# A change to a kernel

A Trainium2 kernel in Tile for eight cores. Each change is traced through the code before it is run; then its result is given, and at the end why.

## The inputs

From the reference program:

~~~python
kernel_name = 'mk_adj_resnorm_d1_adj_r2_b3974e'
_drawn_inputs = setup_float32
def setup_float32(seed: int=0):
    np.random.seed(seed)
    _w = jnp.asarray
    def _rec_inputs():
        import jax
        import jax.numpy as jnp
        _gk = jax.random.key(0)
        x = -0.0002928 + 1 * jax.random.normal(jax.random.fold_in(_gk, 1), (2048, 512), jnp.float32)
        _w = (1.0 + jnp.arange(2048, dtype=jnp.float32)) ** (-0.5)
        _w = _w / _w.mean()
        _pij = jnp.clip(0.00195312 * _w[:, None] * _w[None, :], 0.0, 1.0)
        _a = jax.random.uniform(jax.random.fold_in(_gk, 2), (2048, 2048)) < _pij
        _af = _a.astype(jnp.float32)
        adj = _af
        return (x, adj)
    x, adj = _rec_inputs()
    def _L0_gnn_setup():
        import jax, jax.numpy as jnp
        import numpy as np
        N = 2048
        D_IN = 512
        H = 16
        DH = D_IN // H
        ALPHA = 0.2
        MASK_VAL = -65500.0
        key = jax.random.key(0)
        ks = jax.random.split(key, 7)
        x = jax.random.normal(ks[0], (N, D_IN), dtype=jnp.float32)
        adj = jax.random.randint(ks[1], (N, N), 0, 2).astype(jnp.float32)
        s = 1.0 / np.sqrt(D_IN)
        W_seq = jax.random.normal(ks[2], (D_IN, D_IN), dtype=jnp.float32) * s
        a1 = jax.random.normal(ks[3], (DH,), dtype=jnp.float32) / np.sqrt(DH)
        a2 = jax.random.normal(ks[4], (DH,), dtype=jnp.float32) / np.sqrt(DH)
        W_out = jax.random.normal(ks[5], (D_IN, D_IN), dtype=jnp.float32) * s
        b_out = jax.random.normal(ks[6], (D_IN,), dtype=jnp.float32) * 0.01
        return {'x': x, 'adj': adj, 'W_seq': W_seq, 'a1': a1, 'a2': a2, 'W_out': W_out, 'b_out': b_out}
    _L0_gnn_all = _L0_gnn_setup()
    _L0_gnn_in = {k: v for k, v in _L0_gnn_all.items() if k in ('W_seq', 'a1', 'a2', 'W_out', 'b_out')}
    del _L0_gnn_all
    return {'x': x, 'adj': adj, 'L0_gnn_W_seq': _L0_gnn_in['W_seq'], 'L0_gnn_a1': _L0_gnn_in['a1'], 'L0_gnn_a2': _L0_gnn_in['a2'], 'L0_gnn_W_out': _L0_gnn_in['W_out'], 'L0_gnn_b_out': _L0_gnn_in['b_out']}
def setup_float32(seed=0):
    import zlib
    import numpy as np
    out = dict(_drawn_inputs(seed))
    spreads = {}
    factors = {'L0_gnn_b_out': 7.183}
    for name, (base, spread) in spreads.items():
        noise = np.random.default_rng([zlib.crc32(name.encode()), seed]).standard_normal(out[name].shape)
        drawn = base * np.exp(spread * noise) if base else spread * noise
        out[name] = jnp.asarray(drawn.astype(out[name].dtype))
    for name, factor in factors.items():
        out[name] = (out[name] * factor).astype(out[name].dtype)
    return out
def setup_inputs():
    return {k: jnp.asarray(v).astype(jnp.bfloat16) for k, v in setup_float32(0).items()}
~~~

## The kernel

This version passes the check below.

~~~python
import contextlib
import concourse.bass as bass
import concourse.tile as tile
from concourse import mybir
from concourse.libnrt import PhysicalAddress, get_dma_mask_from_physical, logical_to_physical_core_id
from concourse.masks import make_identity
A = mybir.AluOpType
ACT = mybir.ActivationFunctionType
AX = mybir.AxisListType
ET = mybir.EngineType
BF = mybir.dt.bfloat16
F32 = mybir.dt.float32
G8 = [list(range(8))]
NJ = 16
NI = 16
W33 = 33
BANKS = ((0, 6), (6, 11), (11, 16))
NACT = (0, 0, 2, 0, 2, 0, 2, 2, 0, 2, 2, 0, 2, 2, 0, 0)
SAFE = 20.0
HALVES = (0, 1, 2, 3, 5)
def bank(it):
    b = 0 if it < 6 else 1 if it < 11 else 2
    return b, it - BANKS[b][0]
def input_shard_spec():
    return {"L0_gnn_W_seq": (None, ("core_a", "core_b", "hbm"))}
def exact_attention(tc, xT, w, waf, wa, ident, adj, hid):
    nc = tc.nc
    with (
        tc.sbuf_pool(name="xone", bufs=1) as op,
        tc.sbuf_pool(name="xrow", bufs=2) as rp,
        tc.psum_pool(name="xps", bufs=2) as ps,
    ):
        lo = op.tile([128, 4, 4], BF, name="lo")
        for q in range(2):
            nc.vector.tensor_tensor(out=lo[:, :, q * 2:q * 2 + 2], in0=waf[:, q].rearrange("p (k h) -> p k h", h=2),
                                    in1=wa[:, :, q * 2:q * 2 + 2], op=A.subtract)
        parts = [(v, k) for v in (wa, lo) for k in range(4)]
        zero = op.tile([128, 128], BF, name="zero")
        nc.vector.memset(zero[:], 0.0)
        V = op.tile([128, NJ, 64], BF, name="V")
        s2 = op.tile([128, 2, 2048], F32, name="s2")
        s1 = op.tile([128, NI, 2], F32, name="s1")
        with tc.For_i(0, NJ, 1) as c:
            rows = bass.ds(c * 128, 128)
            pv = ps.tile([128, 512], F32, name="a")
            for k in range(4):
                nc.tensor.matmul(pv[:, 0:64], xT[:, k, rows], w[:, k, :], start=(k == 0), stop=(k == 3))
            nc.vector.tensor_copy(out=V[:, bass.ds(c, 1), :].rearrange("p c d -> p (c d)"), in_=pv[:, 0:64])
            sc = ps.tile([128, 512], F32, name="b")
            for n, (v, k) in enumerate(parts):
                nc.tensor.matmul(sc[:, 0:2], xT[:, k, rows], v[:, k, 0:2], start=(n == 0), stop=(n == 7))
            nc.vector.tensor_copy(out=s1[:, bass.ds(c, 1), :].rearrange("p c h -> p (c h)"), in_=sc[:, 0:2])
        for h in range(2):
            with tc.For_i(0, 2048, 512) as q:
                cols = bass.ds(q, 512)
                sc = ps.tile([128, 512], F32, name="a")
                for n, (v, k) in enumerate(parts):
                    nc.tensor.matmul(sc[:], v[:, k, 2 + h:3 + h].to_broadcast([128, 128]), xT[:, k, cols],
                                     start=(n == 0), stop=(n == 7))
                nc.vector.tensor_copy(out=s2[:, h, cols], in_=sc[:])
        with tc.For_i(0, NI, 1) as it, tc.For_i(0, 2, 1) as h:
            arow = rp.tile([128, 2048], BF, name="arow")
            nc.sync.dma_start(out=arow[:], in_=adj[bass.ds(it * 128, 128), :])
            z = rp.tile([128, 2048], F32, name="z")
            m = rp.tile([128, 4], F32, name="m")
            nc.vector.tensor_copy(out=m[:, 3:4], in_=s1[:, bass.ds(it, 1), bass.ds(h, 1)].rearrange("p c h -> p (c h)"))
            nc.vector.tensor_scalar(out=z[:], in0=s2[:, bass.ds(h, 1), :].rearrange("p h i -> p (h i)"),
                                    scalar1=m[:, 3:4], scalar2=None, op0=A.add)
            nc.vector.scalar_tensor_tensor(out=z[:], in0=z[:], scalar=0.2, in1=z[:], op0=A.mult, op1=A.max)
            nb = rp.tile([128, 2048], F32, name="nb")
            nc.vector.tensor_scalar(out=nb[:], in0=arow[:], scalar1=-1.0, scalar2=65500.0, op0=A.add, op1=A.mult)
            nc.vector.tensor_tensor(out=z[:], in0=z[:], in1=nb[:], op=A.add)
            nc.vector.tensor_reduce(out=m[:, 0:1], in_=z[:], axis=AX.X, op=A.max)
            nc.vector.tensor_scalar(out=m[:, 0:1], in0=m[:, 0:1], scalar1=-1.0, scalar2=None, op0=A.mult)
            P = rp.tile([128, 2048], BF, name="P")
            nc.scalar.activation(out=P[:], in_=z[:], func=ACT.Exp, bias=m[:, 0:1], scale=1.0, accum_out=m[:, 1:2])
            nc.vector.reciprocal(out=m[:, 2:3], in_=m[:, 1:2])
            o = ps.tile([128, 512], F32, name="b")
            nc.tensor.matmul(o[:, 0:32], zero[:], V[:, 0, 0:32], start=True, stop=False, skip_group_check=True)
            with tc.For_i(0, NJ, 1) as c:
                pt = ps.tile([128, 128], BF, name="c")
                nc.tensor.transpose(pt[:], P[:, bass.ds(c * 128, 128)], ident[:])
                PT = rp.tile([128, 128], BF, name="PT")
                nc.vector.tensor_copy(out=PT[:], in_=pt[:])
                nc.tensor.matmul(o[:, 0:32], PT[:], V[:, bass.ds(c, 1), bass.ds(h * 32, 32)].rearrange("p c d -> p (c d)"),
                                 start=False, stop=False, skip_group_check=True)
            nc.vector.tensor_scalar(out=hid[:, bass.ds(it, 1), bass.ds(h * 32, 32)].rearrange("p i d -> p (i d)"),
                                    in0=o[:, 0:32], scalar1=m[:, 2:3], scalar2=None, op0=A.mult)
def kernel(tc, ins, outs):
    nc = tc.nc
    x, adj = ins["x"], ins["adj"]
    out = outs[0]
    with (
        tc.sbuf_pool(name="const", bufs=1) as cp,
        tc.sbuf_pool(name="keep", bufs=1) as kp,
    ):
        w = cp.tile([128, 4, 64], BF, name="w")
        nc.scalar.dma_start(out=w[:], in_=ins["L0_gnn_W_seq"].rearrange("(k p) c -> p k c", p=128))
        a12 = cp.tile([128, 2, 32], BF, name="a12")
        nc.scalar.dma_start(out=a12[:, 0, :], in_=ins["L0_gnn_a1"][:].partition_broadcast(128))
        nc.scalar.dma_start(out=a12[:, 1, :], in_=ins["L0_gnn_a2"][:].partition_broadcast(128))
        nc.scalar.preload_act_table_set("natural_log_exp_and_others")
        wo = kp.tile([128, 4, 512], BF, name="wo")
        bo = cp.tile([1, 512], BF, name="bo")
        xn = kp.tile([128, 2, 512], BF, name="xn")
        hid = kp.tile([128, NI, 64], BF, name="hid")
        hall = kp.tile([128, 2, 8, 64], BF, name="hall")
        ones = cp.tile([128, 256], BF, name="ones")
        nc.vector.memset(ones[:], 1.0)
        ident = cp.tile([128, 128], BF, name="ident")
        make_identity(nc, ident[:])
        eps = cp.tile([128, 1], F32, name="eps")
        nc.gpsimd.memset(eps[:], 1e-5)
        with contextlib.ExitStack() as attention:
            bp = attention.enter_context(tc.sbuf_pool(name="big", bufs=1))
            main = contextlib.ExitStack()
            mpool = main.enter_context(tc.sbuf_pool(name="mm", bufs=6))
            ppool = main.enter_context(tc.sbuf_pool(name="pm", bufs=4))
            wk = main.enter_context(tc.psum_pool(name="work", bufs=2))
            xT = bp.tile([128, 4, 2048], BF, name="xT")
            aT = bp.tile([128, NJ, 2048], BF, name="aT")
            aO = bp.tile([128, NJ, 256], BF, name="aO")
            ih_ = [slice(0, 1024), slice(1024, 2048)]
            for k in range(0, 4, 2):
                nc.sync.dma_start_transpose(xT[:, k:k + 2, ih_[0]], x[ih_[0], k * 128:(k + 2) * 128])
            nc.sync.dma_start_transpose(aT[:, 0:2, ih_[0]], adj[ih_[0], 0:256])
            for k in range(0, 4, 2):
                nc.sync.dma_start_transpose(xT[:, k:k + 2, ih_[1]], x[ih_[1], k * 128:(k + 2) * 128])
            nc.sync.dma_start_transpose(aT[:, 0:2, ih_[1]], adj[ih_[1], 0:256])
            pid = nc.sync.partition_id()
            for c in range(2, NJ, 2):
                nc.sync.dma_start_transpose(aT[:, c:c + 2, :], adj[:, c * 128:(c + 2) * 128])
                if c == 10:
                    nc.sync.dma_start_transpose(aO[:], adj[bass.ds(pid * 256, 256), :])
            nc.sync.dma_start(out=wo[:], in_=ins["L0_gnn_W_out"].rearrange("(k p) c -> p k c", p=128))
            nc.sync.dma_start(out=bo[:], in_=ins["L0_gnn_b_out"][None, :])
            nc.sync.dma_start(out=xn[:], in_=x[bass.ds(pid * 256, 256), :].rearrange("(g p) f -> p g f", p=128))
            wa = cp.tile([128, 4, 4], BF, name="wa")
            prod = cp.tile([128, 2, 8, 32], F32, name="prod")
            waf = cp.tile([128, 2, 8], F32, name="waf")
            wv = w[:].rearrange("p k (h d) -> p (k h) d", d=32)
            for s in range(2):
                eng = nc.vector if s == 0 else nc.gpsimd
                eng.tensor_tensor(
                    out=prod[:, s], in0=wv, in1=a12[:, s, None, :].to_broadcast([128, 8, 32]), op=A.mult)
            for s in range(2):
                nc.vector.tensor_reduce(out=waf[:, s], in_=prod[:, s], axis=AX.X, op=A.add)
                nc.vector.tensor_copy(
                    out=wa[:, :, s * 2:(s + 1) * 2], in_=waf[:, s].rearrange("p (k h) -> p k h", h=2))
            R = bp.tile([128, 2, 2, 1024], BF, name="R")
            G = [cp.tile([128, 8, 2], F32, name=f"G{i}") for i in range(2)]
            nG = [cp.tile([128, 8, 2], F32, name=f"nG{i}") for i in range(2)]
            Fx = [cp.tile([128, 8, 2], F32, name=f"F{i}") for i in range(2)]
            VF = [bp.tile([128, 4, 2, W33], BF, name=f"VF{i}") for i in range(4)]
            VE = [bp.tile([128, 4, 2 * W33], BF, name=f"VE{i}") for i in range(4)]
            smax = cp.tile([128, 2], F32, name="smax")
            cu = cp.tile([128, 2 * W33], BF, name="cu")
            wide = cp.tile([128, 1], BF, name="wide")
            wide_i = cp.tile([1, 1], mybir.dt.int32, name="wide_i")
            emo = cp.tile([128, 2], F32, name="emo")
            em = cp.tile([128, 8, 2], F32, name="em")
            Us = bp.tile([128, NI, 2 * W33], BF, name="Us")
            rec = cp.tile([128, NI, 2], F32, name="rec")
            Ms, Ps = {}, {}
            def keyside_mm(ps, i, ks):
                for k in ks:
                    for c in range(8):
                        nc.tensor.matmul(ps[:, c, :], xT[:, k, (i * 8 + c) * 128:(i * 8 + c + 1) * 128], wa[:, k, :],
                                         start=(k == 0 and c == 0), stop=(k == 3), skip_group_check=True)
            def keyside_act(ps, i):
                nc.scalar.activation(out=G[i][:], in_=ps[:, :, 2:4], func=ACT.Exp, scale=0.8)
                nc.scalar.activation(out=Fx[i][:], in_=ps[:, :, 2:4], func=ACT.Exp, scale=0.2)
                nc.gpsimd.tensor_scalar(out=nG[i][:], in0=G[i][:], scalar1=-1.0, scalar2=None, op0=A.mult)
            def keyside_max(ps, i):
                nc.vector.tensor_reduce(out=smax[:, i:i + 1], in_=ps[:], axis=AX.XY, op=A.max,
                                        apply_absolute_value=True)
            def values_mm(pv, q):
                for c in range(4):
                    for k in range(4):
                        nc.tensor.matmul(pv[:, c].rearrange("p h d -> p (h d)"),
                                         xT[:, k, (q * 4 + c) * 128:(q * 4 + c + 1) * 128], w[:, k, :],
                                         start=(k == 0), stop=(k == 3))
            def values_dve(pv, q):
                fs = Fx[q // 2][:, (q % 2) * 4:(q % 2) * 4 + 4, :]
                nc.vector.tensor_tensor(out=VF[q][:, :, :, 0:32], in0=pv[:],
                                        in1=fs[:, :, :, None].to_broadcast([128, 4, 2, 32]), op=A.mult)
            def values_pool(q):
                sl = slice((q % 2) * 4, (q % 2) * 4 + 4)
                nc.gpsimd.tensor_copy(out=VF[q][:, :, :, 32], in_=Fx[q // 2][:, sl, :])
                nc.gpsimd.tensor_tensor(out=VE[q][:].rearrange("p c (h w) -> p c h w", w=W33), in0=VF[q][:],
                                        in1=G[q // 2][:, sl, :, None].to_broadcast([128, 4, 2, W33]), op=A.mult)
            def new_m(c):
                if c not in Ms:
                    Ms[c] = mpool.tile([128, 2, 2, 1024], BF, name="M")
                return Ms[c]
            def new_p(c):
                if c not in Ps:
                    Ps[c] = ppool.tile([128, 2, 2, 1024], BF, name="P")
                return Ps[c]
            def max_op(c, h, halves):
                M = new_m(c)
                o = M[:, :, h, :] if len(halves) == 2 else M[:, halves[0], h, :]
                r = R[:, :, h, :] if len(halves) == 2 else R[:, halves[0], h, :]
                if h < NACT[c]:
                    nc.scalar.activation(out=o, in_=r, func=ACT.Relu, bias=nG[c // 8][:, c % 8, h:h + 1], scale=1.0)
                else:
                    nc.vector.tensor_scalar(out=o, in0=r, scalar1=G[c // 8][:, c % 8, h:h + 1], scalar2=None, op0=A.max)
            def max_act(c, halves=(0, 1)):
                for h in range(NACT[c]):
                    max_op(c, h, halves)
            def max_dve(c, halves=(0, 1)):
                for h in (1, 0):
                    if h >= NACT[c]:
                        max_op(c, h, halves)
            def mask(eng, c, ih, hs):
                a, b = hs[0], hs[-1] + 1
                if b - a == 1:
                    eng.tensor_tensor(out=new_p(c)[:, ih, a, :], in0=Ms[c][:, ih, a, :], in1=aT[:, c, ih_[ih]], op=A.mult)
                else:
                    eng.tensor_tensor(out=new_p(c)[:, ih, a:b], in0=Ms[c][:, ih, a:b],
                                      in1=aT[:, c, None, ih_[ih]].to_broadcast([128, 2, 1024]), op=A.mult)
            RQ = [(1, 0), (1, 1), (0, 0), (0, 1)]
            def r_mm(rps, ih, n, ks):
                h, f = RQ[n]
                o = ih * 1024 + f * 512
                for k in ks:
                    nc.tensor.matmul(rps[n][:], wa[:, k, h:h + 1].to_broadcast([128, 128]), xT[:, k, o:o + 512],
                                     start=(k == 0), stop=(k == 3))
            def r_exp(rps, ih, n):
                h, f = RQ[n]
                nc.scalar.activation(out=R[:, ih, h, f * 512:(f + 1) * 512], in_=rps[n][:], func=ACT.Exp, scale=-0.8)
            with tc.manual_schedule(engines={ET.PE, ET.DVE, ET.Activation, ET.Pool}):
                with tc.psum_pool(name="pro", bufs=6) as pro:
                    dm = pro.tile([128, 512], F32, name="pp")
                    for _ in range(18):
                        nc.tensor.matmul(dm[:, 0:256], ones[:, 0:128], ones[:], start=True, stop=True)
                    rps = [pro.tile([128, 512], F32, name="pp") for _ in range(4)]
                    kps = wk.tile([128, 8, 4], F32, name="wkps")
                    for ks in ((0, 1), (2, 3)):
                        r_mm(rps, 0, 0, ks)
                        r_mm(rps, 0, 1, ks)
                        keyside_mm(kps, 0, ks)
                    for n in (2, 3):
                        r_mm(rps, 0, n, range(4))
                    r_exp(rps, 0, 0)
                    r_exp(rps, 0, 1)
                    keyside_act(kps, 0)
                    r_exp(rps, 0, 2)
                    r_exp(rps, 0, 3)
                    pv = wk.tile([128, 4, 2, 32], F32, name="wkps")
                    values_mm(pv, 0)
                    max_op(0, 1, (0,))
                    mask(nc.gpsimd, 0, 0, (1,))
                    keyside_max(kps, 0)
                    for c in HALVES[1:]:
                        if NACT[c] < 2:
                            max_op(c, 1, (0,))
                    mask(nc.gpsimd, 1, 0, (1,))
                    max_op(0, 0, (0,))
                    max_op(1, 0, (0,))
                    mask(nc.vector, 0, 0, (0,))
                    values_dve(pv, 0)
                    values_pool(0)
                    mask(nc.vector, 1, 0, (0,))
                    for c in HALVES[2:]:
                        if not NACT[c]:
                            max_op(c, 0, (0,))
                        max_act(c, (0,))
                    rps = [pro.tile([128, 512], F32, name="pp") for _ in range(4)]
                    kps1 = wk.tile([128, 8, 4], F32, name="wkps")
                    for n in range(4):
                        r_mm(rps, 1, n, (0, 1))
                    keyside_mm(kps1, 1, (0, 1))
                    for n in range(4):
                        r_mm(rps, 1, n, (2, 3))
                    keyside_mm(kps1, 1, (2, 3))
                    for n in range(4):
                        r_exp(rps, 1, n)
                    keyside_act(kps1, 1)
                with tc.psum_pool(name="acc", bufs=1, reuse_waits="tile") as accp:
                    Uacc = [accp.tile([128, n - m, 2, W33], F32, name=f"U{i}") for i, (m, n) in enumerate(BANKS)]
                    Aacc = [accp.tile([128, n - m, 2, W33], F32, name=f"A{i}") for i, (m, n) in enumerate(BANKS)]
                    def adj_ve(c):
                        n = NACT[c] * W33
                        for it in range(NI) if n else ():
                            b, o = bank(it)
                            nc.tensor.matmul(Aacc[b][:, o].rearrange("p h w -> p (h w)")[:, 0:n],
                                             aT[:, c, it * 128:(it + 1) * 128], VE[c // 4][:, c % 4, 0:n],
                                             start=False, stop=False, skip_group_check=True)
                    def acc_mm(acc, src, c, its, first):
                        for it in its:
                            b, o = bank(it)
                            for h in range(2):
                                nc.tensor.matmul(acc[b][:, o, h, :],
                                                 src[c][:, it // 8, h, (it % 8) * 128:(it % 8 + 1) * 128],
                                                 VF[c // 4][:, c % 4, h, :], start=(first and o == 0 and h == 0),
                                                 stop=False, skip_group_check=True)
                    half = [range(NI // 2), range(NI // 2, NI)]
                    def u_mm(c, its=range(NI)):
                        acc_mm(Uacc, Ms, c, its, c == 0)
                    def a_mm(c, its=range(NI)):
                        acc_mm(Aacc, Ps, c, its, c == 0)
                    for c in range(NJ):
                        last = c == NJ - 1
                        if c == 11:
                            dg = wk.tile([128, 2], F32, name="wkps")
                            for g in range(2):
                                for j in range(NJ):
                                    nc.tensor.matmul(dg[:, g:g + 1], aO[:, j, g * 128:(g + 1) * 128], ones[:, 0:1],
                                                     start=(j == 0), stop=(j == NJ - 1))
                        adj_ve(c)
                        if c == 0:
                            for e in range(4):
                                u_mm(e, half[0])
                            for e in range(2):
                                a_mm(e, half[0])
                        if c == 0:
                            for h in (1, 0):
                                for e in HALVES:
                                    if h >= NACT[e]:
                                        max_op(e, h, (1,))
                            for e in HALVES:
                                max_act(e, (1,))
                            keyside_max(kps1, 1)
                        for e in (c + 1,) if c < 11 else (12, 13) if c == 11 else (14, 15) if c == 12 else ():
                            if e not in HALVES:
                                max_act(e)
                                max_dve(e)
                        mask(nc.gpsimd, c, 1, (1,))
                        if c >= 2:
                            mask(nc.vector, c, 0, (0, 1))
                        if c == 11:
                            nc.vector.tensor_scalar(out=emo[:], in0=dg[:], scalar1=0.0, scalar2=None, op0=A.is_equal)
                        mask(nc.vector, c, 1, (0,))
                        if c in (1, 4, 6):
                            q = (1, 4, 6).index(c) + 1
                            pv = wk.tile([128, 4, 2, 32], F32, name="wkps")
                            values_mm(pv, q)
                            values_dve(pv, q)
                            values_pool(q)
                        if c < 4:
                            u_mm(c, half[1])
                        elif c < 12:
                            u_mm(c)
                        elif c == 12:
                            for j in range(12, NJ):
                                u_mm(j)
                            for it in range(NI):
                                b, o = bank(it)
                                nc.tensor.matmul(Uacc[b][:, o].rearrange("p h d -> p (h d)"), ones[:, 0:128], cu[:],
                                                 start=False, stop=False, skip_group_check=True)
                        if c >= 1:
                            a_mm(c - 1, half[1] if c <= 2 else range(NI))
                        if c == 6:
                            nc.vector.tensor_scalar(out=smax[:, 0:1], in0=smax[:, 0:1], scalar1=smax[:, 1:2],
                                                    scalar2=None, op0=A.max)
                            nc.vector.tensor_scalar(out=wide[:], in0=smax[:, 0:1], scalar1=SAFE, scalar2=None, op0=A.is_le)
                        if c == 7:
                            fl = wk.tile([1, 1], F32, name="wkps")
                            nc.tensor.matmul(fl[:], wide[:], ones[:, 0:1], start=True, stop=True)
                            nc.vector.tensor_scalar(out=wide_i[:], in0=fl[:], scalar1=128.0, scalar2=None, op0=A.is_lt)
                        if c == 9:
                            cps = wk.tile([128, 2 * W33], F32, name="wkps")
                            order = [j for j in sorted(range(NJ), key=lambda j: -NACT[j]) if NACT[j]]
                            for j in order:
                                n = NACT[j] * W33
                                nc.tensor.matmul(cps[:, 0:n], ones[:, 0:128], VE[j // 4][:, j % 4, 0:n],
                                                 start=(j == order[0]), stop=(j == order[-1]), skip_group_check=True)
                        if c == 10:
                            nc.gpsimd.memset(hall[:, 0, 0, 0:1], 0.0)
                            nc.gpsimd.memset(em[:], 0.0)
                        if c == 13:
                            with tc.collective(replica_groups=G8, shared_outs=[em[:]], sems=1) as cc:
                                cc.remote_dma_broadcast_einops(em[:], emo[:], remote_sem=cc.sems[0],
                                                               repeat="R p f -> S p R f")
                                cc.wait_inc(cc.sems[0], 16, acquire=[em[:]])
                        if c == 11:
                            nc.vector.tensor_scalar(out=cu[:], in0=cps[:], scalar1=1.0 / 64, scalar2=None, op0=A.mult)
                            nc.vector.scalar_tensor_tensor(out=cu[64:128], in0=cps[64:128], scalar=1.0 / 64,
                                                           in1=cu[64:128], op0=A.mult, op1=A.subtract)
                    for it in range(NI):
                        b, o = bank(it)
                        nc.scalar.activation(out=Us[:, it, :], in_=Uacc[b][:, o].rearrange("p h w -> p (h w)"),
                                             func=ACT.Copy, scale=em[:, it // 2, it % 2:it % 2 + 1])
                    for it in range(NI):
                        b, o = bank(it)
                        nc.tensor.matmul(Aacc[b][:, o].rearrange("p h w -> p (h w)"), ident[:], Us[:, it, :],
                                         start=False, stop=False, skip_group_check=True)
                    acc_mm(Aacc, Ps, NJ - 1, range(NI), False)
                    for _ in range(5):
                        dm = wk.tile([128, 512], F32, name="wkps")
                        nc.tensor.matmul(dm[:], ident[:], aT[:, 0, 0:512], start=True, stop=True)
                    for b, (m, n) in enumerate(BANKS):
                        nc.vector.reciprocal(out=rec[:, m:n], in_=Aacc[b][:, :, :, 32])
                        nc.vector.tensor_tensor(out=hid[:, m:n].rearrange("p i (h d) -> p i h d", d=32),
                                                in0=Aacc[b][:, :, :, 0:32],
                                                in1=rec[:, m:n, :, None].to_broadcast([128, n - m, 2, 32]), op=A.mult)
            main.close()
            flag = nc.values_load(wide_i[0:1, 0:1], min_val=0, max_val=1)
            with tc.If(flag != 0, preferred_fallthrough_block=False):
                exact_attention(tc, xT, w, waf, wa, ident, adj, hid)
        with (
            tc.sbuf_pool(name="tail", bufs=1, reuse_waits="tile") as bp,
            tc.psum_pool(name="fin", bufs=1, reuse_waits="tile") as dp_,
        ):
            yo = [bp.tile([128, 512], BF, name=f"yo{g}") for g in range(2)]
            po = [[dp_.tile([128, 256], F32, name=f"po{g}{f}") for f in range(2)] for g in range(2)]
            cs = [slice(0, 256), slice(256, 512)]
            for g in range(2):
                for f in range(2):
                    nc.tensor.matmul(po[g][f][:], ones[0:1, 0:128], bo[:, cs[f]], start=True, stop=False)
            with tc.collective(replica_groups=G8, shared_outs=[hall[:]], sems=1) as cc:
                inc = cc.remote_dma_broadcast_einops(hall[:], hid[:], remote_sem=cc.sems[0],
                                                     rearrange="R p (S g) f -> S p g R f", sizes={"g": 2})
                cc.wait_inc(cc.sems[0], 16, acquire=[hall[:]])
            pt = [dp_.tile([128, 4, 128], BF, name=f"pt{g}") for g in range(2)]
            hT = [bp.tile([128, 4, 128], BF, name=f"hT{g}") for g in range(2)]
            t = [bp.tile([128, 512], F32, name=f"t{g}") for g in range(2)]
            y = [bp.tile([128, 512], F32, name=f"y{g}") for g in range(2)]
            yb = [bp.tile([128, 512], BF, name=f"yb{g}") for g in range(2)]
            st = [bp.tile([128, 2, 6], F32, name=f"st{g}") for g in range(2)]
            mv = [bp.tile([128, 2], F32, name=f"mv{g}") for g in range(2)]
            rs = [bp.tile([128, 1], F32, name=f"rs{g}") for g in range(2)]
            def expo(g, f):
                nc.scalar.activation(out=t[g][:, cs[f]], in_=po[g][f][:], func=ACT.Exp)
            def relu_x(g, f):
                nc.vector.scalar_tensor_tensor(out=y[g][:, cs[f]], in0=po[g][f][:], scalar=0.0, in1=xn[:, g, cs[f]],
                                               op0=A.max, op1=A.add)
            def elu(g, f):
                nc.vector.scalar_tensor_tensor(out=yb[g][:, cs[f]], in0=t[g][:, cs[f]], scalar=1.0, in1=y[g][:, cs[f]],
                                               op0=A.min, op1=A.add)
            def stats(g, f):
                nc.vector.bn_stats(out=st[g][:, f, :], in_=yb[g][:, cs[f]])
            def aggr(g):
                nc.vector.bn_aggr(out=mv[g][:], in_=st[g][:])
            def rstd(g):
                nc.scalar.activation(out=rs[g][:], in_=mv[g][:, 1:2], func=ACT.Ln, bias=eps[:], scale=1.0)
                nc.scalar.activation(out=rs[g][:], in_=rs[g][:], func=ACT.Exp, scale=-0.5)
            def norm(g):
                nc.vector.tensor_scalar(out=yo[g][:], in0=yb[g][:], scalar1=mv[g][:, 0:1], scalar2=rs[g][:],
                                        op0=A.subtract, op1=A.mult)
            with tc.manual_schedule(engines={ET.DVE, ET.Activation, ET.PE}):
                for g in range(2):
                    for k in range(4):
                        nc.tensor.transpose(pt[g][:, k, :], hall[:, g, 2 * k:2 * k + 2, :].rearrange("p r f -> p (r f)"), ident[:])
                nc.vector.tensor_copy(out=hT[0][:], in_=pt[0][:])
                nc.scalar.copy(out=hT[1][:], in_=pt[1][:])
                for g in range(2):
                    for f in range(2):
                        for k in range(4):
                            nc.tensor.matmul(po[g][f][:], hT[g][:, k, :], wo[:, k, cs[f]], start=False,
                                             stop=(k == 3))
                for g in range(2):
                    relu_x(g, 0)
                    expo(g, 0)
                    relu_x(g, 1)
                    expo(g, 1)
                    if g:
                        norm(0)
                    elu(g, 0)
                    stats(g, 0)
                    elu(g, 1)
                    stats(g, 1)
                    aggr(g)
                    rstd(g)
                norm(1)
            ev = [bp.tile([128, 8, 512], BF, name=f"ev{g}") for g in range(2)]
            ov = out.rearrange("(r g p) f -> g p r f", g=2, r=8)
            parts = [(0, slice(0, 64)), (0, slice(64, 128)), (1, slice(0, 64)), (1, slice(64, 128))]
            with tc.collective(replica_groups=G8, shared_outs=[ev[0][:], ev[1][:]], sems=4) as cc:
                for arm in tc.SwitchCoreId([ET.Pool, ET.SP], n=128):
                    rank = arm.logical % 8
                    if rank:
                        dp = logical_to_physical_core_id(arm.logical - rank, 0)
                        dst = PhysicalAddress.from_phys(dp)
                        mask = get_dma_mask_from_physical(int(arm) % 128, dp)
                        for n, (g, ps) in enumerate(parts):
                            cc.remote_dma(ev[g][ps, rank, :], yo[g][ps, :], remote_sem=cc.sems[n], pid=dst.pnc,
                                          routing_id=dst.rid, dma_engine_mask=mask)
                    else:
                        cc.wait_entry_barrier(synchronizes=[ev[0][:], ev[1][:]])
                        tot = sum(
                            bin(get_dma_mask_from_physical(
                                logical_to_physical_core_id(arm.logical + r, 0), int(arm) % 128)).count("1")
                            for r in range(1, 8))
                        for n, (g, ps) in enumerate(parts):
                            if n % 2 == 0:
                                nc.sync.dma_start(out=ov[g][:, 0, :], in_=yo[g][:])
                            cc.wait_inc(cc.sems[n], tot, acquire=[ev[g][ps]])
                            nc.sync.dma_start(out=ov[g][ps, 1:8, :], in_=ev[g][ps, 1:8, :])
~~~

## The check

Each version is built for the chip and then run in the instruction-level simulator with its race detector on. The run must end, and the outputs must be finite and agree with the reference within bounds. A version can fail by a data race, a semaphore race, a deadlock, NaN or inf, wrong values, a read of memory that it has not written, or a refusal by the build. The simulator fills memory that was never written with NaN and refuses most reads of bytes that still belong to an earlier tile. Tile gives a tile its slot at its first write; tiles of one tag take their slots in the order in which the code first writes them, while other ready work may be reordered; a deadlock over slots is found when the kernel is built.

## Change 1, to the kernel above

~~~diff
--- before.py
+++ after.py
@@ -15,7 +15,7 @@
 NI = 16
 W33 = 33
 BANKS = ((0, 6), (6, 11), (11, 16))
-NACT = (0, 0, 2, 0, 2, 0, 2, 2, 0, 2, 2, 0, 2, 2, 0, 0)
+NACT = (0, 0, 2, 0, 2, 0, 2, 2, 0, 2, 2, 0, 2, 2, 1, 0)
 SAFE = 20.0
 HALVES = (0, 1, 2, 3, 5)
 def bank(it):
@@ -128,10 +128,9 @@
                 nc.sync.dma_start_transpose(xT[:, k:k + 2, ih_[1]], x[ih_[1], k * 128:(k + 2) * 128])
             nc.sync.dma_start_transpose(aT[:, 0:2, ih_[1]], adj[ih_[1], 0:256])
             pid = nc.sync.partition_id()
+            pid_act = nc.scalar.partition_id()
             for c in range(2, NJ, 2):
                 nc.sync.dma_start_transpose(aT[:, c:c + 2, :], adj[:, c * 128:(c + 2) * 128])
-                if c == 10:
-                    nc.sync.dma_start_transpose(aO[:], adj[bass.ds(pid * 256, 256), :])
             nc.sync.dma_start(out=wo[:], in_=ins["L0_gnn_W_out"].rearrange("(k p) c -> p k c", p=128))
             nc.sync.dma_start(out=bo[:], in_=ins["L0_gnn_b_out"][None, :])
             nc.sync.dma_start(out=xn[:], in_=x[bass.ds(pid * 256, 256), :].rearrange("(g p) f -> p g f", p=128))
@@ -219,6 +218,9 @@
                 else:
                     eng.tensor_tensor(out=new_p(c)[:, ih, a:b], in0=Ms[c][:, ih, a:b],
                                       in1=aT[:, c, None, ih_[ih]].to_broadcast([128, 2, 1024]), op=A.mult)
+            def mask_last(eng, cols):
+                eng.tensor_tensor(out=new_p(NJ - 1)[:, 1, 1, cols], in0=Ms[NJ - 1][:, 1, 1, cols],
+                                  in1=aT[:, NJ - 1, 1024 + cols.start:1024 + cols.stop], op=A.mult)
             RQ = [(1, 0), (1, 1), (0, 0), (0, 1)]
             def r_mm(rps, ih, n, ks):
                 h, f = RQ[n]
@@ -322,16 +324,23 @@
                             for e in HALVES:
                                 max_act(e, (1,))
                             keyside_max(kps1, 1)
+                        if c == 6:
+                            nc.scalar.dma_start_transpose(aO[:], adj[bass.ds(pid_act * 256, 256), :])
                         for e in (c + 1,) if c < 11 else (12, 13) if c == 11 else (14, 15) if c == 12 else ():
                             if e not in HALVES:
                                 max_act(e)
                                 max_dve(e)
-                        mask(nc.gpsimd, c, 1, (1,))
+                        if c < NJ - 1:
+                            mask(nc.gpsimd, c, 1, (1,))
+                        else:
+                            mask_last(nc.gpsimd, slice(0, 512))
                         if c >= 2:
                             mask(nc.vector, c, 0, (0, 1))
                         if c == 11:
                             nc.vector.tensor_scalar(out=emo[:], in0=dg[:], scalar1=0.0, scalar2=None, op0=A.is_equal)
                         mask(nc.vector, c, 1, (0,))
+                        if c == NJ - 1:
+                            mask_last(nc.vector, slice(512, 1024))
                         if c in (1, 4, 6):
                             q = (1, 4, 6).index(c) + 1
                             pv = wk.tile([128, 4, 2, 32], F32, name="wkps")
@@ -349,8 +358,8 @@
                                 b, o = bank(it)
                                 nc.tensor.matmul(Uacc[b][:, o].rearrange("p h d -> p (h d)"), ones[:, 0:128], cu[:],
                                                  start=False, stop=False, skip_group_check=True)
-                        if c >= 1:
-                            a_mm(c - 1, half[1] if c <= 2 else range(NI))
+                        if c >= 2:
+                            a_mm(c - 2, half[1] if c <= 3 else range(NI))
                         if c == 6:
                             nc.vector.tensor_scalar(out=smax[:, 0:1], in0=smax[:, 0:1], scalar1=smax[:, 1:2],
                                                     scalar2=None, op0=A.max)
@@ -382,6 +391,7 @@
                         b, o = bank(it)
                         nc.scalar.activation(out=Us[:, it, :], in_=Uacc[b][:, o].rearrange("p h w -> p (h w)"),
                                              func=ACT.Copy, scale=em[:, it // 2, it % 2:it % 2 + 1])
+                    a_mm(NJ - 2)
                     for it in range(NI):
                         b, o = bank(it)
                         nc.tensor.matmul(Aacc[b][:, o].rearrange("p h w -> p (h w)"), ident[:], Us[:, it, :],
@@ -390,11 +400,20 @@
                     for _ in range(5):
                         dm = wk.tile([128, 512], F32, name="wkps")
                         nc.tensor.matmul(dm[:], ident[:], aT[:, 0, 0:512], start=True, stop=True)
-                    for b, (m, n) in enumerate(BANKS):
+                    def recip(b):
+                        m, n = BANKS[b]
                         nc.vector.reciprocal(out=rec[:, m:n], in_=Aacc[b][:, :, :, 32])
+                    def scale(b):
+                        m, n = BANKS[b]
                         nc.vector.tensor_tensor(out=hid[:, m:n].rearrange("p i (h d) -> p i h d", d=32),
                                                 in0=Aacc[b][:, :, :, 0:32],
                                                 in1=rec[:, m:n, :, None].to_broadcast([128, n - m, 2, 32]), op=A.mult)
+                    recip(0)
+                    scale(0)
+                    recip(1)
+                    recip(2)
+                    scale(1)
+                    scale(2)
             main.close()
             flag = nc.values_load(wide_i[0:1, 0:1], min_val=0, max_val=1)
             with tc.If(flag != 0, preferred_fallthrough_block=False):
@@ -458,8 +477,8 @@
                     if g:
                         norm(0)
                     elu(g, 0)
+                    elu(g, 1)
                     stats(g, 0)
-                    elu(g, 1)
                     stats(g, 1)
                     aggr(g)
                     rstd(g)
~~~

### Trace

1. The hunks, in order.
 a. `NACT[14]` goes from 0 to 1. It touches `max_act`/`max_dve` for M(14), `adj_ve(14)` (33 columns), and the `cps` order.
 b. `pid_act` is added on ScalarE. The transpose of `aO` leaves the sync queue.
 c. `mask_last` is new: P(15), half 1, head 1, a column range.
 d. At c == 6, `aO` is transposed from the scalar queue. At c == 15 the last mask is split between GpSimd and VectorE.
 e. `a_mm` lags by 2 instead of 1 and starts at c == 2. This touches Aacc banks 0 to 2 and the `P` tag (4 slots).
 f. `a_mm(NJ - 2)` is added after the `Us` copies.
 g. `recip`/`scale` reorder the closing VectorE work over Aacc, `rec` and `hid`.
 h. In the tail, `elu(g, 1)` moves before `stats(g, 0)`.

2. `NACT[14] = 1`. Head 0 of chunk 14 becomes `Relu(R - G)` on ScalarE, which is max(R,G) - G, and head 1 stays a VectorE max. Is the missing G put back? `adj_ve(14)` has n = 33 and adds `VE[3][:, 2, 0:33]`, which is G·VF for head 0, to columns 0 to 32 of each Aacc group. For U, `cps` sums over `order`. Chunk 14 sorts last, behind the chunks with value 2, and adds 33 columns. The first, j = 2, starts with 66 columns, so every bit is set before the narrower one. VE[3] is written by `values_pool(3)` at c == 6, before c == 9. Head 0 is corrected on both sides, and `nG[1]` comes from `keyside_act(kps1, 1)`. This closes.

3. The `aO` transpose on the scalar queue. Two transposing streams in flight corrupt each other, as the Trainium skill states in its DMA page, so the scalar transpose must wait for the sync ones. Tile serializes transposing DMAs on different streams. Can that wait become a cycle? The sync transposes read `x` and `adj` and write `xT` and `aT`, which no compute writes, so they finish without ScalarE's compute. The copies of `wo`, `bo` and `xn` do not depend on ScalarE's compute either. `aO` is read first by `dg` at c == 11, under the same tile name. Offset `pid_act * 256` with 256 rows stays inside 2048. ScalarE may stall, but nothing waits on it in return.

4. The split last mask. GpSimd writes columns 0 to 511 and VectorE 512 to 1023 of `P[:, 1, 1]`. The `aT` slices are 1024:1536 and 1536:2048, each 512 wide. All operands are SBUF bf16. The union equals the old mask. Both precede `acc_mm(Aacc, Ps, NJ - 1, ...)`. Closed.

5. Slots of `P` under the longer lag. P(c) takes the slot of P(c-4). The last reader `a_mm(c-4)` is now issued at trip c-2, two trips before P(c) is first written. P(4) needs `a_mm(0, half[1])`, issued at c == 2. P(15) needs `a_mm(11)`, issued at c == 13. At the end P(12) to P(15) fill four slots. No cycle.

6. Coverage of `a_mm`. At c == 0, half 0 of chunks 0 and 1 is done. At c == 2 and 3, half 1 of chunks 0 and 1. At c == 4 to 15, full chunks 2 to 13. Then 14 by the added line and 15 by `acc_mm`. Each chunk is counted once.

7. Which matmul starts each Aacc bank? `start=(first and o == 0 and h == 0)`, with `first` true only for chunk 0. Bank 0 has it 0 to 5, bank 1 it 6 to 10, bank 2 it 11 to 15. `a_mm(0, half[0])` at c == 0 covers it 0 to 7, so it starts bank 0 at it = 0 and bank 1 at it = 6. Bank 2 is started at it = 11, which lies in half 1. That call formerly ran at c == 1 (`a_mm(c - 1, half[1] ...)`) and now runs at c == 2 (`a_mm(c - 2, half[1] ...)`).

8. Does anything accumulate into bank 2 before that? `adj_ve(c)` is called near the top of each trip. `NACT[0]` and `NACT[1]` are 0, so trips 0 and 1 issue nothing. `NACT[2]` is 2, so trip 2 issues 16 matmuls with `start=False`, those for it = 11 to 15 into `Aacc[2]`. Further down in the same trip comes `a_mm(0, half[1])`, whose it = 11, h = 0 matmul has `start=True`. PE is in `manual_schedule`, so it keeps the written order. In the old order the start came at c == 1, ahead of `adj_ve(2)`. Now it follows.

9. Effect. The PSUM page of the Trainium skill says that a starting matmul clears the written bits of the whole 2 KiB bank over the quadrants written, and that a later non-starting matmul overwrites where the bit is clear. So chunk 0's matmuls overwrite every 33-column group of it = 11 to 15, both heads: 5·66 columns, all of what `adj_ve(2)` wrote. Chunk 2's G·VF correction is lost for query rows 1408 to 2047. Whatever `adj_ve(2)` first accumulated onto (the bank held `pro` tiles before) is overwritten as well, although that early accumulation is itself onto bytes that Aacc never wrote. Banks 0 and 1 started at c == 0 and are unaffected.

10. Finite or not? Chunk 2 then contributes only max(R,G) - G, zero wherever G ≥ R. Take a row whose only neighbours lie in keys 256 to 383. In those rows the weight is about 0.58, the mean degree about 4·0.58 = 2.3, and the expected number of edges in chunk 2 about 0.19. A row with edges there and nowhere else has chance near e^-2.1·0.17 ≈ 0.02, so about 13 of the 640 rows. For about half of each head's such rows G exceeds R. The degree is not zero, so `emo` is 0 and `Us` adds 0. Column 32 is then exactly 0, `reciprocal` gives inf, and the numerator 0 times inf is NaN in `hid`. Other rows with an edge in chunk 2 get finite wrong weights. The exact branch would rewrite `hid`, but it runs only when a score magnitude passes 20, which scores of order 1 do not.

11. The remaining places. `recip`/`scale` write each `rec` range before its `scale` reads it. `a_mm(14)` reads P(14), masked at c == 14. `stats(g, 0)` still follows `elu(g, 0)`, and `yb` halves are disjoint. All close.

12. Weighing. The late start of bank 2 is certain on every schedule, since PE order is fixed. It drops chunk 2's correction for the last five query tiles. The result is zero denominators in about a dozen rows, so NaN is forecast, with wrong finite values in the neighbouring rows. A lesser possibility is that the early accumulation onto the earlier tile's bytes is refused first. Nothing else found would fail.

Verdict before the run: it produces NaN or inf (chance of passing: 3 in 100).

### Result

The version read memory that it had not written, or went out of bounds.

~~~text
concourse.bass_interp.WorkerFailure: Worker process crashed during simulation: 1 (exit code 1), 2 (exit code 1), 3 (exit code 1), 4 (exit code 1), 5 (exit code 1), 6 (exit code 1), 7 (exit code 1), 8 (exit code 1)
Worker 1 raised RuntimeError: Attempt to read data for psum tensor A2_382 (id: 18) accessed memory that's potentially conflicting with
- pp_315 (line 271, id: 10)
(The other workers' errors are in this exception's `raised`, and on stderr.)
~~~

## Trying a fix

Step 8 names the late start. A2_382 (id 18) is Aacc[2]; the accumulating matmul of adj_ve(2) reads bytes still marked as pp_315's (line 271, id 10), a tile of pool pro. a_mm(0, half[1]) must precede adj_ve(2); later chunks keep the lag of two.

~~~diff
--- before.py
+++ after.py
@@ -311,4 +311,6 @@
                                     nc.tensor.matmul(dg[:, g:g + 1], aO[:, j, g * 128:(g + 1) * 128], ones[:, 0:1],
                                                      start=(j == 0), stop=(j == NJ - 1))
+                        if c == 2:
+                            a_mm(0, half[1])
                         adj_ve(c)
                         if c == 0:
@@ -359,6 +361,6 @@
                                 nc.tensor.matmul(Uacc[b][:, o].rearrange("p h d -> p (h d)"), ones[:, 0:128], cu[:],
                                                  start=False, stop=False, skip_group_check=True)
-                        if c >= 2:
-                            a_mm(c - 2, half[1] if c <= 3 else range(NI))
+                        if c >= 3:
+                            a_mm(c - 2, half[1] if c == 3 else range(NI))
                         if c == 6:
                             nc.vector.tensor_scalar(out=smax[:, 0:1], in0=smax[:, 0:1], scalar1=smax[:, 1:2],
~~~

TensorE keeps written order, so chunk 0's it = 11 matmul starts bank 2 before the correction of chunk 2 adds to it. Both halves of P(0) are masked in or before trip 0, and P(4) still finds its slot freed in trip 2. Every chunk is still added once. The remaining risk is a fault the crash hid, likeliest around the scalar-queue transpose or the split last mask; the trace closes both. Chance of passing: 88 in 100.

The patched version passed the check.

The run confirms the opening order of `Aacc[2]` in the simulator; the patched version was not run on a chip. The patch cures the fault and keeps the lag of two. It gives up only the late place in trip 2: the half-1 matmuls of chunk 0 now stand before `adj_ve(2)` and `u_mm(2, half[1])`. No second place needs mending while `NACT[0]` and `NACT[1]` stay 0. No hunk was tested alone.

## Why change 1 failed

The deciding rule is in the PSUM page of the Trainium skill: a matmul that does not start a group adds where the written bit is set, and that add is the read refused here. Before the change, the opening matmul in trip 1 protected `adj_ve(2)`. A chip would lose chunk 2's correction in query rows 1408 to 2047 (not run).

The trace in hindsight. The forecast of NaN was wrong, though steps 7 and 8 reach the cause. Step 12 is false in "NaN is forecast" and in calling the refusal "a lesser possibility": the accumulating read comes in trip 2, long before `reciprocal`, so the refusal is met first. Step 9 had already noted "bytes that Aacc never wrote" without ranking it.

Step 10's "about 0.58" recounts to about 0.56 averaged over rows 1408 to 2047, so the mean degree is about 2.2, the edges in chunk 2 about 0.18 instead of 0.19, and the rows about 14 instead of 13. The NaN itself was not run.

The patched version keeps the chunk counting of step 6, the slots of step 5 and the split mask of step 4, and its pass bears these out in the simulator only. Step 3 rests on Tile serializing the transposes.

To carry over. When a lag or reorder moves the matmul that opens a PSUM bank, list every other `start=False` matmul of its sums into that bank, on the quadrants that the opening one writes, in PE order and check that each still follows the opening one. If one does not, and the bank's bytes still belong to an earlier tile and their written bits are set, the simulator refuses the accumulating read before any wrong value is seen.
